# A change to a kernel

A Trainium2 kernel in raw Bass. Each change is traced through the code before it is run; then its result is given, and at the end why.

## The inputs

From the reference program:

~~~python
kernel_name = 'mk_prb_d1_jaxref_r4_d8c6cd'
~~~

The reference program's inputs, by name, type and shape:

~~~text
L0_attn_x: float32 [8, 1024, 256]
L0_attn_in_proj_w: float32 [1160, 256]
L0_attn_conv_w: float32 [640, 4]
L0_attn_conv_b: float32 [640]
L0_attn_dt_bias: float32 [8]
L0_attn_lambda_base: float32 [8, 32]
L0_attn_theta_base: float32 [8, 32]
L0_attn_theta_w1: float32 [256, 48]
L0_attn_theta_w2: float32 [48, 256]
L0_attn_viscosity_eta: float32 [8, 32]
L0_attn_D: float32 [8]
L0_attn_norm_w: float32 [512]
L0_attn_out_proj_w: float32 [256, 512]
L0_ffn_router_w: float32 [256, 8]
L0_ffn_router_b: float32 [8]
L0_ffn_expert_w: float32 [8, 256, 256]
L0_ffn_expert_b: float32 [8, 256]
~~~

## The kernel

This version passes the check below. Parts that the changes do not touch are left out, as marked.

~~~python
import concourse.bass as bass
from concourse import mybir
from contextlib import ExitStack
import math
F32 = mybir.dt.float32
I32 = mybir.dt.int32
ALU = mybir.AluOpType
ACT = mybir.ActivationFunctionType
AX_X = mybir.AxisListType.X
P = 128
BATCH, SEQ, D_MODEL = 8, 1024, 256
TOKENS = BATCH * SEQ
KT = D_MODEL // P
D_INNER, HEADS, HEADDIM, NBLK, LORA, D_CONV = 512, 8, 64, 32, 48, 4
PAIRS = HEADS // 2
TILES = TOKENS // P
EXPERTS = 8
SLOT_TILES = TILES + EXPERTS
SLOTS = SLOT_TILES * P
MT = 256
TPM = MT // P
CH = 64
CPT, CPM = P // CH, MT // CH
MPS = SEQ // MT
MACROS = TOKENS // MT
XBC_T = 5
GROUP = 4
LN_EPS, RMS_EPS = 1e-5, 1e-5
ROUND = 1.5 * 2.0 ** 23
TWO_PI = 2.0 * math.pi
MAX_DECAY = 60.0
LEVELS = int(math.log2(CH))
TRIG = TWO_PI * (1.0 - 2.0 ** -22)
# ... lines 34 to 38 left out
CONST_W = _at
# ... lines 40 to 43 left out
COLS_W = _at
def mixer_and_experts(nc, x, const, halvings, cols, w_in, w_small, w_lora1, w_lora2, w_out, rows, w_exp, b_exp, out):
    ctx = ExitStack()
    with ctx:
        def sb(name, shape, dt=F32):
            return ctx.enter_context(nc.sbuf_tensor(name, shape, dt))
        def sem(name):
            return ctx.enter_context(nc.semaphore(name))
        def scratch(name, shape):
            return nc.dram_tensor(name, shape, F32, kind="Internal").ap()
# ... lines 54 to 73 left out
            def __init__(self, name, width):
                self.t, self.width, self.at = sb(name, [P, width]), width, 0
            def again(self):
                self.at = 0
            def take(self, *dims):
                n = math.prod(dims)
                assert self.at + n <= self.width
                v = self.t[:, self.at:self.at + n]
                self.at += n
                if len(dims) == 2:
                    v = v.rearrange("p (a b) -> p a b", a=dims[0])
                if len(dims) == 3:
                    v = v.rearrange("p (a b c) -> p a b c", a=dims[0], b=dims[1])
                return v
# ... lines 88 to 90 left out
        pst = [ctx.enter_context(nc.psum_tensor(f"ps{n}", [P, 2, 512], F32)) for n in range(4)]
        def bank(n):
            return pst[n // 2][:, n % 2, :]
        def k(name):
            a, w = CONST[name]
            return cst[:, a:a + w]
        def c(name, n=0, w=1):
            a = COLS[name][0] + n
            return col[:, a:a + w]
# ... lines 100 to 111 left out
        N_WEIGHTS = 9
# ... lines 113 to 120 left out
        GROUPS = TILES // GROUP
        HALF = GROUPS // 2
        GT = GROUP * P
# ... lines 124 to 223 left out
        TE = TILES * EXPERTS
# ... lines 225 to 239 left out
        def over(v, *shape):
            return v.broadcast_to([P, *shape])
# ... lines 242 to 256 left out
                def step(ins):
                    done[0] += 1
                    ins.then_inc(rv, 1)
                    dve.wait_ge(rv, done[0])
# ... lines 261 to 333 left out
                nc.tensor.matmul(bank(3), k("before"), flat, start=True, stop=True).then_inc(rp, 1)
# ... lines 335 to 341 left out
            def _(pool):
                pool.wait_ge(rv, 34)
                for t in range(TILES):
                    pool.indirect_dma_start(table_d, bass.IndirectOffsetOnAxis(ap=slot_of[:, t:t + 1], axis=0), xn_all[:, t, :], None).then_inc(scattered, 16)
                pool.wait_ge(scattered, 16 * TILES)
# ... lines 347 to 352 left out
        E_HALF = SLOT_TILES // GROUP // 2
# ... lines 354 to 357 left out
            def _(sp):
                with sp.Fori(0, E_HALF) as i:
                    for b in range(2):
                        sp.wait_ge(e_turned[b], i)
                        sp.dma_start(e_in[b], table_d[bass.ds((2 * i + b) * GT, GT), :].rearrange("(t p) d -> p t d", p=P)).then_inc(e_loaded[b], 16)
# ... lines 363 to 402 left out
                            e = dve.value_load(tile_expert[0:1, bass.ds((2 * i + b) * GROUP + t, 1)], min_val=0, max_val=EXPERTS - 1)
                            nc.vector.tensor_tensor(e_out[b][:, t, :], e_Y[b][:, t // 2, (t % 2) * D_MODEL:(t % 2 + 1) * D_MODEL],
                                                    b8[:, bass.ds(e, 1), :].rearrange("p o d -> p (o d)"), ALU.add).then_inc(e_added[b], 1)
        r_tokens.again(), r_route.again(), r_tiles.again(), r_expw.again()
        theta, lam, decay, phase, frac, whole, wave, eneg = (r_tokens.take(PAIRS, MT) for _ in range(8))
        quad = whole
        wave_dec, quad_dec, quad_grow = theta, lam, phase
        rep = r_expw.take(6, MT)
        c_in = [r_tokens.take(PAIRS, MT) for _ in range(2)]
        c_own = [r_tokens.take(PAIRS, MT) for _ in range(2)]
        grow = [r_tokens.take(PAIRS, MT) for _ in range(2)]
        b_up = [r_tokens.take(PAIRS, MT) for _ in range(2)]
        z_gate = [r_route.take(PAIRS, MT) for _ in range(2)]
# ... lines 416 to 478 left out
        REPS = 4
        def expand(v, *shape):
            return v.broadcast_to([v.shape[0], *shape])
        def two_ago(m, halved, per):
            if halved:
                return per * m
            return per * (m - 1) if not (isinstance(m, int) and m == 0) else 0
        def reference(v, ch, level):
            half = CH >> (level + 1)
            blocks = v[:, :, ch * P:(ch + 1) * P].rearrange("p q (n w) -> p q n w", w=2 * half)
            return [blocks[:, q] for q in range(PAIRS)], [blocks[:, q, :, half - 1:half].broadcast_to([P, P // (2 * half), 2 * half]) for q in range(PAIRS)]
# ... lines 490 to 511 left out
            def load_x(i, j, ch):
                t = (MPS * i + j) * TPM + ch
                n = MPS * i + j
                sp.wait_ge(s["xplus"], TPM * n)
                sp.dma_start(x_tile[ch][:, :], x[bass.ds(t * P, P), :]).then_inc(x_loaded[ch], 16)
            def store(i, j, ch):
                t = (MPS * i + j) * TPM + ch
                sp.wait_ge(s["final"], t + 1)
                sp.dma_start(out[bass.ds(t * P, P), :], o_tile[ch][:, :]).then_inc(o_stored[ch], 16)
            def body(i, js, last):
                for j in js:
                    left = MPS - 1 - j if last else MPS
                    for ch in range(TPM):
                        load_x(i, j, ch)
                    if left >= 3:
                        load(i, j + 3)
                    store(i, j, 0)
                    if left >= 2:
                        replicate(i, j + 2)
                    store(i, j, 1)
# ... lines 532 to 549 left out
                with sp.Fori(0, BATCH - 1) as i:
                    body(i, range(MPS), False)
                body(BATCH - 1, range(MPS), True)
            for ch in range(TPM):
                sp.wait_ge(o_stored[ch], 16 * MACROS)
        def tensor_mixer(pe, halved):
            epos = grow[1] if halved else decay
            def parity(j):
                return 0 if halved else j % 2
            def project(dst, n, b):
                for kt in range(KT):
                    last = nc.tensor.matmul(dst, win[:, kt, n * P:(n + 1) * P], xn_in[b][:, kt, :], start=(kt == 0), stop=(kt == KT - 1))
                return last
            def front_x(i, j):
                m, n, b = MPS * i + j, 2 * i + j // 2, j % 2
                pe.wait_ge(xn_loaded[b], 16 * n + 16)
                pe.wait_ge(s["zevac"], 2 * m)
                project(bank_a[:, 0:MT], 0, b)
                project(bank_a[:, MT:], 1, b).then_inc(s["xproj"], 1)
                project(bank_b[:, 0:MT], 2, b)
                project(bank_b[:, MT:], 3, b).then_inc(s["xproj"], 1)
                pe.wait_ge(s["xevac"], 3 * m + 1)
                project(bank_a[:, 0:MT], 4, b)
                for kt in range(KT):
                    last = nc.tensor.matmul(bank_a[0:LORA, MT:], wl1[:, kt, :], xn_in[b][:, kt, :], start=(kt == 0), stop=(kt == KT - 1))
                last.then_inc(s["xproj"], 1)
            def front_theta(i, j):
                m = MPS * i + j
                pe.wait_ge(s["xevac"], 3 * m + 3)
                for q in range(PAIRS):
                    dst = (bank_b, bank_a)[q // 2][:, (q % 2) * MT:(q % 2 + 1) * MT]
                    last = nc.tensor.matmul(dst, wl2[:, q * P:(q + 1) * P], hidden[:, :], start=True, stop=True)
                    if q % 2:
                        last.then_inc(s["thproj"], 1)
            def front_z(i, j):
                m, b = MPS * i + j, j % 2
                for h, dst in enumerate((bank_b, bank_a)):
                    pe.wait_ge(s["clipped"], 2 * m + h + 1)
                    project(dst[:, 0:MT], XBC_T + 2 * h, b)
                    project(dst[:, MT:], XBC_T + 2 * h + 1, b).then_inc(s["zproj"], 1)
# ... lines 590 to 601 left out
            def back_scores(i, j, ch, turned=1):
                m, b, t = MPS * i + j, parity(j), (MPS * i + j) * TPM + ch
                here = slice(ch * P, (ch + 1) * P)
                pe.wait_ge(s["bup"], 4 * (m + 1))
                pe.wait_ge(s["xdt"], TPM * (m + turned))
                pe.wait_ge(s["bevac"], t)
                for q in range(PAIRS):
                    last = nc.tensor.transpose(bank_t[:, q * P:(q + 1) * P], b_up[b][:, q, here], ident)
                last.then_inc(s["bturned"], 1)
                pe.wait_ge(s["cown"], m + 1)
                if halved:
                    for level in range(LEVELS + 1):
                        ln, lb = LEVELS * t + level, level % 2
                        pe.wait_ge(s["lmasked"], 2 * ((LEVELS + 1) * t + level))
                        if level < LEVELS:
                            pe.wait_ge(s["lbdec"], ln + 1)
                            pe.wait_ge(s["lcdec"], ln + 1)
                        for e in range(2):
                            part = slice(e * HEADDIM, (e + 1) * HEADDIM)
                            for q in range(PAIRS):
                                lhs, rhs = (level_b[lb][part, q, :], level_c[lb][part, q, :]) if level < LEVELS else (wave[part, q, here], c_own[b][part, q, here])
                                last = nc.tensor.matmul(bank_s[:, e, q * P:(q + 1) * P], lhs, rhs, start=True, stop=True)
                            last.then_inc(s["lscored"], 1)
                    return
                pe.wait_ge(s["grown"], m + 1)
                pe.wait_ge(s["masked"], 2 * t)
                for q in range(PAIRS):
                    for e in range(2):
                        part = slice(e * HEADDIM, (e + 1) * HEADDIM)
                        last = nc.tensor.matmul(bank_s[:, e, q * P:(q + 1) * P], grow[b][part, q, here], c_own[b][part, q, here], start=True, stop=True)
                        if q == PAIRS - 1:
                            last.then_inc(s["scored"], 1)
            def back_update(i, j, ch, c):
                b, t = parity(j), (MPS * i + j) * TPM + ch
                u, rows_c = CPT * t + c, slice(c * CH, (c + 1) * CH)
                pe.wait_ge(s["bevac"], t + 1)
                pe.wait_ge(s["stated"], 2 * u)
                for q in range(PAIRS):
                    last = nc.tensor.matmul(bank_u[:, q * P:(q + 1) * P], b_tok[ch][rows_c, q, :], x_dt[j % 2][rows_c, ch, q * P:(q + 1) * P], start=True, stop=True)
                last.then_inc(s["upd"], 1)
            def back_y(i, j, ch):
                b, t = parity(j), (MPS * i + j) * TPM + ch
                pe.wait_ge(s["masked"], 2 * t + 2)
                pe.wait_ge(s["cin"], MPS * i + j + 1)
                pe.wait_ge(s["gated"], t)
                pe.wait_ge(s["statein"], CPT * t + 1)
                for q in range(PAIRS):
                    dst = bank_y[:, q * P:(q + 1) * P]
                    for e in range(2):
                        nc.tensor.matmul(dst[e * HEADDIM:(e + 1) * HEADDIM, :], x_dt[j % 2][:, ch, q * P + e * HEADDIM:q * P + (e + 1) * HEADDIM],
                                         att[ch][:, e * PAIRS + q, :], start=True, stop=False, skip_group_check=True)
                    for n in range(CPT):
                        here = slice(n * CH, (n + 1) * CH)
                        last = nc.tensor.matmul(dst[:, here], state_in[n][:, q, :], c_in[b][:, q, ch * P + n * CH:ch * P + (n + 1) * CH],
                                                start=False, stop=True, skip_group_check=True)
                last.then_inc(s["yout"], 1)
            def back_out(i, j, ch):
                t = (MPS * i + j) * TPM + ch
                pe.wait_ge(s["gsum"], t + 1)
                pe.wait_ge(s["final"], t)
                for q in range(PAIRS):
                    nc.tensor.matmul(bank_o[:, 0:D_MODEL], g[ch][:, q, :], wout[:, q, :], start=(q == 0), stop=(q == PAIRS - 1))
                pe.wait_ge(s["squared"], t + 1)
                for q in range(PAIRS):
                    last = nc.tensor.matmul(bank_o[:, D_MODEL:D_MODEL + 1], gsq[:, q, :], k("ones")[:, 0:1], start=(q == 0), stop=(q == PAIRS - 1))
                last.then_inc(s["oproj"], 1)
            def body(i, js, last):
                for j in js:
                    left = MPS - 1 - j if last else MPS
                    if left >= 1:
                        front_z(i, j + 1)
                    back_scores(i, j, 0)
                    back_update(i, j, 0, 0)
                    if left >= 1:
                        front_turn(i, j + 1)
                    if left >= 2:
                        front_x(i, j + 2)
                    back_update(i, j, 0, 1)
                    back_scores(i, j, 1, 2 if left >= 1 else 1)
                    back_y(i, j, 0)
                    back_update(i, j, 1, 0)
                    if left >= 2:
                        front_theta(i, j + 2)
                    back_out(i, j, 0)
                    back_update(i, j, 1, 1)
                    back_y(i, j, 1)
                    back_out(i, j, 1)
            pe.wait_ge(m_ready, 2)
            if halved:
                with pe.Fori(0, BATCH) as i:
                    for j in range(MPS):
# ... lines 693 to 712 left out
        def scalar_mixer(act, halved):
            epos = grow[1] if halved else decay
            def parity(j):
                return 0 if halved else j % 2
            def front_x(i, j):
                m, b = MPS * i + j, j % 2
                act.wait_ge(s["convd"], 15 * m)
                act.wait_ge(s["halo"], m)
                for n, (dst, w) in enumerate(((bank_a, 2), (bank_b, 2), (bank_a, 1))):
                    act.wait_ge(s["xproj"], 3 * m + n + 1)
                    src = dst[:, 0:w * MT].rearrange("p (n t) -> p n t", n=w)
                    nc.scalar.activation(x_pre[b][:, 2 * n:2 * n + w, D_CONV - 1:], src, ACT.Copy)
                    for d in range(w):
                        ct = 2 * n + d
                        last = nc.scalar.activation(conv[:, ct, :], src[:, d, :], ACT.Identity, bias=c("conv_b", ct),
                                                    scale=c("conv_w", ct * D_CONV + D_CONV - 1))
                    if n == 2:
                        act.wait_ge(s["thproj"], 2 * m)
                        last = nc.scalar.activation(hidden[0:LORA, :], bank_a[0:LORA, MT:], ACT.Tanh)
                    last.then_inc(s["xevac"], 1)
# ... lines 733 to 737 left out
                    act.wait_ge(s["zproj"], 2 * m + h + 1)
                    nc.scalar.activation(z_gate[b][:, 2 * h:2 * h + 2, :], src.rearrange("p (n t) -> p n t", n=2), ACT.Silu).then_inc(s["zevac"], 1)
            def front_lambda(i, j):
                m = MPS * i + j
                act.wait_ge(s["clipped"], 2 * m + 2)
                act.wait_ge(s["rsum"], 4 * m)
                act.wait_ge(s["cquad"], m)
                act.wait_ge(s["cown"], m)
                nc.scalar.activation(lam, theta, ACT.Square, scale=TWO_PI).then_inc(s["lamsq"], 1)
                act.wait_ge(s["lamsq"], m + 1)
                for q in range(PAIRS):
                    last = nc.scalar.activation(lam[:, q, :], lam[:, q, :], ACT.Identity, bias=c("lb", q), scale=c("eta", q))
                last.then_inc(s["lamd"], 1)
            def front_silu(i, j):
# ... lines 752 to 757 left out
            def front_skip(i, j):
                m, b = MPS * i + j, j % 2
                act.wait_ge(s["silu"], m + 1)
                act.wait_ge(s["gsum"], two_ago(m, halved, TPM))
                for q in range(PAIRS):
                    last = nc.scalar.activation(x_skip[b][:, q, :], xbc[:, q, :], ACT.Copy, scale=c("D", q))
                last.then_inc(s["xd"], 1)
            def front_trig(i, j):
                m = MPS * i + j
                act.wait_ge(s["fracd"], m + 1)
                act.wait_ge(s["grown"], m)
                act.wait_ge(s["wavedec"], m)
                act.wait_ge(s["quadgrow"], m)
                act.wait_ge(s["quaddec"], m)
                if halved:
                    act.wait_ge(s["dwave"], m)
                    act.wait_ge(s["cown"], m)
                    act.wait_ge(s["lscored"], 2 * (LEVELS + 1) * TPM * m)
                nc.scalar.activation(quad, frac, ACT.Abs).then_inc(s["fabs"], 1)
                nc.scalar.activation(wave, frac, ACT.Sin, scale=TRIG)
                act.wait_ge(s["fabs"], m + 1)
                nc.scalar.activation(quad, quad, ACT.Sin, scale=-TRIG, bias=k("halfpi")).then_inc(s["trig"], 1)
            def front_exp(i, j):
                m = MPS * i + j
                act.wait_ge(s["rsum"], 4 * (m + 1))
                act.wait_ge(s["wavedec"], m)
                act.wait_ge(s["quaddec"], m)
                act.wait_ge(s["cquad"], m)
                act.wait_ge(s["cin"], m)
                act.wait_ge(s["headdec"], m)
                if halved:
                    act.wait_ge(s["stated"], 2 * CPM * m)
                nc.scalar.activation(eneg, decay, ACT.Exp, scale=-1.0)
                nc.scalar.activation(end_dec[:, :, :], decay.rearrange("p q (c t) -> p c q t", c=CPM)[:, :, :, CH - 1], ACT.Exp, scale=-1.0).then_inc(s["negd"], 1)
                if halved:
                    act.wait_ge(s["tail"], m + 1)
                    nc.scalar.activation(epos, epos, ACT.Exp).then_inc(s["expd"], 1)
                else:
                    act.wait_ge(s["negd"], m + 1)
                    nc.scalar.activation(epos, decay, ACT.Exp).then_inc(s["expd"], 1)
            def back_b(i, j, ch):
                t = (MPS * i + j) * TPM + ch
                act.wait_ge(s["bturned"], t + 1)
                act.wait_ge(s["upd"], CPT * (t - 1 if ch else t))
                nc.scalar.activation(b_tok[ch].rearrange("p q s -> p (q s)"), bank_t, ACT.Copy).then_inc(s["bevac"], 1)
            def back_levels(i, j, ch):
                t = (MPS * i + j) * TPM + ch
                for level in range(LEVELS):
                    act.wait_ge(s["signed"], LEVELS * t + level + 1)
                    nc.scalar.activation(level_e[level % 2], level_e[level % 2], ACT.Exp).then_inc(s["lexpd"], 1)
            def back_square(i, j, ch):
                t = (MPS * i + j) * TPM + ch
                act.wait_ge(s["gsum"], t + 1)
                act.wait_ge(s["oproj"], t)
                nc.scalar.activation(gsq, g[ch], ACT.Square).then_inc(s["squared"], 1)
            def body(i, js, last):
                for j in js:
                    left = MPS - 1 - j if last else MPS
                    if left >= 1:
                        front_trig(i, j + 1)
                        front_z(i, j + 1)
                    back_b(i, j, 0)
                    if left >= 1:
                        front_skip(i, j + 1)
                        front_exp(i, j + 1)
                    if left >= 2:
                        front_x(i, j + 2)
                    back_b(i, j, 1)
                    if left >= 2:
                        front_lambda(i, j + 2)
                    back_square(i, j, 0)
                    if left >= 2:
                        front_silu(i, j + 2)
                    back_square(i, j, 1)
# ... lines 832 to 856 left out
                front_silu(0, 1)
                with act.Fori(0, BATCH - 1) as i:
                    body(i, range(MPS), False)
                body(BATCH - 1, range(MPS), True)
        def vector_mixer(dve, halved):
            epos = grow[1] if halved else decay
            def parity(j):
                return 0 if halved else j % 2
            def front_halo(i, j):
                m, b = MPS * i + j, j % 2
                dst = x_pre[b][:, :, 0:D_CONV - 1]
                if j % MPS == 0:
                    nc.vector.memset(dst, 0.0).then_inc(s["halo"], 1)
                else:
                    dve.wait_ge(s["xevac"], 3 * m)
                    nc.vector.tensor_copy(dst, x_pre[1 - b][:, :, MT:]).then_inc(s["halo"], 1)
            def front_conv(i, j):
                m, b = MPS * i + j, j % 2
                dve.wait_ge(s["xevac"], 3 * m + 3)
                dve.wait_ge(s["halo"], m + 1)
                for tap in range(D_CONV - 1):
                    for ct in range(XBC_T):
                        if tap:
                            dve.wait_ge(s["convd"], 15 * m + (tap - 1) * XBC_T + ct + 1)
                        nc.vector.scalar_tensor_tensor(conv[:, ct, :], x_pre[b][:, ct, tap:tap + MT], c("conv_w", ct * D_CONV + tap),
                                                       conv[:, ct, :], ALU.mult, ALU.add).then_inc(s["convd"], 1)
            def front_clip(i, j):
                m = MPS * i + j
                dve.wait_ge(s["lamsq"], m)
                dve.wait_ge(s["psum"], 4 * m)
                dve.wait_ge(s["cwave"], m)
                dve.wait_ge(s["dwave"], m)
                for h, src in enumerate((bank_b, bank_a)):
                    dve.wait_ge(s["thproj"], 2 * m + h + 1)
                    nc.vector.tensor_scalar(theta[:, 2 * h:2 * h + 2, :], src.rearrange("p (n t) -> p n t", n=2), 0.25, -0.25,
                                            ALU.min, ALU.max).then_inc(s["clipped"], 1)
            def front_sums(i, j):
                m = MPS * i + j
                dve.wait_ge(s["lamdt"], m + 1)
                dve.wait_ge(s["expd"], m)
                dve.wait_ge(s["grown"], m)
                dve.wait_ge(s["quadgrow"], m)
                for q in range(PAIRS):
                    nc.vector.tensor_tensor_scan(decay[:, q, :], k("restart"), lam[:, q, :], 0.0, ALU.mult, ALU.add).then_inc(s["rsum"], 1)
                dve.wait_ge(s["angle"], m + 1)
                dve.wait_ge(s["fracd"], m)
                dve.wait_ge(s["bup"], 4 * m)
                for q in range(PAIRS):
                    start = k("quarter") if j % MPS == 0 else frac[:, q, MT - 1:MT]
                    nc.vector.tensor_tensor_scan(phase[:, q, :], expand(k("ones")[:, 0:1], MT), theta[:, q, :], start, ALU.mult, ALU.add).then_inc(s["psum"], 1)
                dve.wait_ge(s["psum"], 4 * (m + 1))
                dve.wait_ge(s["quadgrow"], m)
                dve.wait_ge(s["quaddec"], m)
                nc.vector.tensor_scalar(whole, phase, ROUND, -ROUND, ALU.add, ALU.add).then_inc(s["rounded"], 1)
            def front_xdt(i, j):
                m, b = MPS * i + j, j % 2
                dve.wait_ge(s["upd"], two_ago(m, halved, CPM))
                dve.wait_ge(s["yout"], two_ago(m, halved, TPM))
                for ch in range(TPM):
                    dve.wait_ge(s["xturned"], TPM * m + ch + 1)
                    dt_col = dt_tok[:, bass.ds(m * TPM + ch, 1), :].rearrange("p o h -> p (o h)")[:, :, None]
                    nc.vector.tensor_tensor(x_dt[b][:, ch, :].rearrange("p (h d) -> p h d", h=HEADS), bank_t.rearrange("p (h d) -> p h d", h=HEADS),
                                            dt_col.broadcast_to([P, HEADS, HEADDIM]), ALU.mult).then_inc(s["xdt"], 1)
            def front_bc(i, j):
                m, b = MPS * i + j, parity(j)
                both = [P, PAIRS, MT]
                if halved:
                    by_chunk = [v.rearrange("p q (c t) -> p (q c) t", c=CPM) for v in (epos, decay)]
                    dve.wait_ge(s["quadgrow"], m)
                    dve.wait_ge(s["rsum"], 4 * (m + 1))
                    nc.vector.tensor_tensor(by_chunk[0], by_chunk[1], by_chunk[1][:, :, CH - 1:CH].broadcast_to([P, PAIRS * CPM, CH]), ALU.subtract).then_inc(s["tail"], 1)
                dve.wait_ge(s["trig"], m + 1)
                dve.wait_ge(s["expd"], m + 1)
                dve.wait_ge(s["yout"], two_ago(m, halved, TPM))
                nc.vector.tensor_tensor(grow[b], wave, epos, ALU.mult).then_inc(s["grown"], 1)
                dve.wait_ge(s["psum"], 4 * (m + 1))
                nc.vector.tensor_tensor(wave_dec, wave, eneg, ALU.mult).then_inc(s["wavedec"], 1)
                dve.wait_ge(s["repd"], 16 * REPS * (m + 1))
                dve.wait_ge(s["wavedec"], m + 1)
                nc.vector.tensor_tensor(c_in[b], rep[:, 2:3, :].broadcast_to(both), wave_dec, ALU.mult).then_inc(s["cwave"], 1)
                dve.wait_ge(s["cb"], 4 * (m + 1))
                nc.vector.tensor_tensor(c_own[b], rep[:, 4:5, :].broadcast_to(both), wave if halved else wave_dec, ALU.mult).then_inc(s["dwave"], 1)
            def front_sum(i, j):
                m, b = MPS * i + j, parity(j)
                dve.wait_ge(s["grown"], m + 1)
                dve.wait_ge(s["bquad"], m + 1)
                for c in range(CPM):
                    here = slice(c * CH, (c + 1) * CH)
                    nc.vector.scalar_tensor_tensor(b_up[b][:, :, here], grow[b][:, :, here], rep[:, 0, (c + 1) * CH - 1:(c + 1) * CH], quad_grow[:, :, here],
                                                   ALU.mult, ALU.subtract).then_inc(s["bup"], 1)
                dve.wait_ge(s["cquad"], m + 1)
                dve.wait_ge(s["cwave"], m + 1)
                nc.vector.tensor_tensor(c_in[b], c_in[b], eneg, ALU.add).then_inc(s["cin"], 1)
                dve.wait_ge(s["dquad"], m + 1)
                dve.wait_ge(s["dwave"], m + 1)
                nc.vector.tensor_tensor(c_own[b], c_own[b], quad if halved else quad_dec, ALU.add).then_inc(s["cown"], 1)
            def back_levels(i, j, ch):
                m, t = MPS * i + j, (MPS * i + j) * TPM + ch
                here = slice(ch * P, (ch + 1) * P)
                over_pairs = [P, PAIRS, P]
                dve.wait_ge(s["cown"], m + 1)
                def apart(level):
                    ln, dst = LEVELS * t + level, level_e[level % 2]
# ... lines 960 to 969 left out
                    dve.wait_ge(s["apart"], ln + 1)
                    nc.vector.tensor_tensor(dst, dst, level_signs[:, level:level + 1, :].broadcast_to(over_pairs), ALU.mult).then_inc(s["signed"], 1)
                def add(level):
                    ln = (LEVELS + 1) * t + level
# ... lines 974 to 989 left out
                for level in range(LEVELS + 1):
                    if level + 1 < LEVELS:
                        apart(level + 1)
                    if level < LEVELS:
                        dve.wait_ge(s["lexpd"], LEVELS * t + level + 1)
                        if level >= 2:
                            dve.wait_ge(s["lscored"], 2 * ((LEVELS + 1) * t + level - 1))
                        nc.vector.tensor_tensor(level_c[level % 2], c_own[0][:, :, here], level_e[level % 2], ALU.mult).then_inc(s["lcdec"], 1)
                    add(level)
            def back_mask(i, j, ch):
                t = (MPS * i + j) * TPM + ch
                dve.wait_ge(s["yout"], t - 1 if ch else t)
                for h in range(2):
                    dve.wait_ge(s["scored"], 2 * t + h + 1)
                    nc.vector.tensor_tensor(att[ch][:, 4 * h:4 * h + 4, :], bank_s[:, h, :].rearrange("p (h t) -> p h t", h=4),
                                            k("causal")[:, None, :].broadcast_to([P, 4, P]), ALU.mult).then_inc(s["masked"], 1)
            def back_state(i, j, ch, c):
                u = ((MPS * i + j) * TPM + ch) * CPT + c
                dve.wait_ge(s["upd"], u + 1)
                dve.wait_ge(s["statein"], u)
                for e in range(2):
                    part = slice(e * HEADDIM, (e + 1) * HEADDIM)
                    new = bank_u[part, :].rearrange("p (q d) -> p q d", q=PAIRS)[:, :, part]
                    if halved:
                        for q in range(PAIRS):
                            last = nc.vector.scalar_tensor_tensor(state[part, q, :], state_in[c][part, q, part], end_dec[part, ch * CPT + c, q:q + 1], new[:, q, :], ALU.mult, ALU.add)
                    else:
                        last = nc.vector.tensor_tensor(state[part, :, :], new, state_in[c][part, :, part], ALU.add)
                    last.then_inc(s["stated"], 1)
            def back_gate(i, j, ch):
                b, t = j % 2, (MPS * i + j) * TPM + ch
                here = slice(ch * P, (ch + 1) * P)
                dve.wait_ge(s["yout"], t + 1)
                dve.wait_ge(s["oproj"], t - 1 if ch else t)
                dve.wait_ge(s["squared"], t - 1 if ch else t)
                nc.vector.tensor_tensor(g[ch], bank_y.rearrange("p (q t) -> p q t", q=PAIRS), z_gate[b][:, :, here], ALU.mult).then_inc(s["gated"], 1)
                dve.wait_ge(s["gated"], t + 1)
                nc.vector.tensor_tensor(g[ch], g[ch], x_skip[b][:, :, here], ALU.add).then_inc(s["gsum"], 1)
            def back_final(i, j, ch):
                n, t = MPS * i + j, (MPS * i + j) * TPM + ch
                dve.wait_ge(x_loaded[ch], 16 * n + 16)
                dve.wait_ge(e_loaded2[ch], 16 * n + 16)
                gate_col = gate[:, bass.ds(t, 1)]
                nc.vector.scalar_tensor_tensor(x_tile[ch][:, :], e_tile[ch][:, :], gate_col, x_tile[ch][:, :], ALU.mult, ALU.add).then_inc(s["xplus"], 1)
                dve.wait_ge(s["oproj"], t + 1)
                nc.vector.tensor_scalar(ms[ch][:, :], bank_o[:, D_MODEL:D_MODEL + 1], 1.0 / D_INNER, RMS_EPS, ALU.mult, ALU.add).then_inc(s["meansq"], 1)
                dve.wait_ge(s["rmsd"], t + 1)
                dve.wait_ge(s["xplus"], t + 1)
                dve.wait_ge(o_stored[ch], 16 * n)
                nc.vector.scalar_tensor_tensor(o_tile[ch][:, :], bank_o[:, 0:D_MODEL], rms[ch][:, :], x_tile[ch][:, :], ALU.mult, ALU.add).then_inc(s["final"], 1)
            def body(i, js, last):
                for j in js:
                    left = MPS - 1 - j if last else MPS
                    back_mask(i, j, 0)
                    back_state(i, j, 0, 0)
                    if left >= 1:
                        front_xdt(i, j + 1)
                        front_bc(i, j + 1)
                    back_state(i, j, 0, 1)
                    back_mask(i, j, 1)
                    if left >= 2:
                        front_halo(i, j + 2)
                        front_conv(i, j + 2)
                    back_gate(i, j, 0)
                    back_state(i, j, 1, 0)
                    if left >= 1:
                        front_sum(i, j + 1)
                    if left >= 2:
                        front_clip(i, j + 2)
                    back_final(i, j, 0)
                    back_state(i, j, 1, 1)
                    back_gate(i, j, 1)
                    if left >= 2:
                        front_sums(i, j + 2)
                    back_final(i, j, 1)
            nc.vector.memset(hidden[32:LORA + 1, :], 1.0).then_inc(m_ready, 1)
            nc.vector.memset(state_in[0][:, :, :], 0.0).then_inc(m_zero, 1)
            nc.vector.memset(state_in[1][:, :, :], 0.0).then_inc(m_zero, 1)
            if halved:
                dve.wait_ge(table_in, 32)
                with dve.Fori(0, BATCH) as i:
                    for j in range(MPS):
# ... lines 1072 to 1077 left out
                        front_sum(i, j)
                        for ch in range(TPM):
                            back_levels(i, j, ch)
                            for part in range(CPT):
                                back_state(i, j, ch, part)
                            back_gate(i, j, ch)
                            back_final(i, j, ch)
            else:
                front_halo(0, 0)
                front_clip(0, 0)
                front_conv(0, 0)
                front_sums(0, 0)
                front_xdt(0, 0)
# ... lines 1091 to 1095 left out
                front_sums(0, 1)
                with dve.Fori(0, BATCH - 1) as i:
                    body(i, range(MPS), False)
                body(BATCH - 1, range(MPS), True)
        def gpsimd_mixer(pool, halved):
            epos = grow[1] if halved else decay
            def parity(j):
                return 0 if halved else j % 2
            def front_dt(i, j):
                m, n, b = MPS * i + j, 2 * i + j // 2, j % 2
                pool.wait_ge(dt_loaded[b], 32 * (n + 1))
                pool.wait_ge(s["lamsq"], m + 1)
                nc.gpsimd.tensor_tensor(theta, theta, dt_in[b], ALU.mult).then_inc(s["angle"], 1)
                pool.wait_ge(s["lamd"], m + 1)
                nc.gpsimd.tensor_tensor(lam, lam, dt_in[b], ALU.mult).then_inc(s["lamdt"], 1)
            def front_frac(i, j):
                m = MPS * i + j
                pool.wait_ge(s["rounded"], m + 1)
                pool.wait_ge(s["trig"], m)
                nc.gpsimd.tensor_tensor(frac, phase, whole, ALU.subtract).then_inc(s["fracd"], 1)
            def front_head(i, j):
                m, b = MPS * i + j, j % 2
                shape = [P, CPM * PAIRS, 2]
                pool.wait_ge(s["negd"], m + 1)
                nc.gpsimd.tensor_tensor(head_dec[b][:, :, :].rearrange("p c (q e) -> p (c q) e", e=2), end_dec[:, :, :].rearrange("p c q -> p (c q)")[:, :, None].broadcast_to(shape),
                                        k("ownhead")[:, None, :].broadcast_to(shape), ALU.mult).then_inc(s["headdec"], 1)
            def front_skip(i, j):
                m, b = MPS * i + j, j % 2
                pool.wait_ge(s["zevac"], 2 * m + 2)
                pool.wait_ge(s["xd"], m + 1)
                nc.gpsimd.tensor_tensor(x_skip[b], x_skip[b], z_gate[b], ALU.mult).then_inc(s["xskip"], 1)
            def front_cb(i, j):
                m = MPS * i + j
                b_both, c_re, c_im, re, im = rep[:, 0:2, :], rep[:, 2:3, :], rep[:, 3:4, :], rep[:, 4, :], rep[:, 5, :]
                pool.wait_ge(s["repd"], 16 * REPS * (m + 1))
                pool.wait_ge(s["cown"], m)
                nc.gpsimd.tensor_tensor(rep[:, 4:6, :], c_re.broadcast_to([P, 2, MT]), b_both, ALU.mult).then_inc(s["cb"], 1)
                nc.gpsimd.tensor_tensor(cb_part, c_im.broadcast_to([P, 2, MT]), b_both, ALU.mult).then_inc(s["cb"], 1)
                pool.wait_ge(s["cb"], 4 * m + 2)
                nc.gpsimd.tensor_tensor(re, re, cb_part[:, 1, :], ALU.subtract).then_inc(s["cb"], 1)
                nc.gpsimd.tensor_tensor(im, im, cb_part[:, 0, :], ALU.add).then_inc(s["cb"], 1)
            def front_bc(i, j):
                m = MPS * i + j
                pool.wait_ge(s["trig"], m + 1)
                pool.wait_ge(s["expd"], m + 1)
                nc.gpsimd.tensor_tensor(quad_grow, quad, epos, ALU.mult).then_inc(s["quadgrow"], 1)
                pool.wait_ge(s["rsum"], 4 * (m + 1))
                nc.gpsimd.tensor_tensor(quad_dec, quad, eneg, ALU.mult).then_inc(s["quaddec"], 1)
            def front_products(i, j):
                m = MPS * i + j
                both = [P, PAIRS, MT]
                b_ends = rep[:, 1, :].rearrange("p (c t) -> p c t", c=CPM)[:, None, :, CH - 1:CH]
                by_chunk = quad_grow.rearrange("p q (c t) -> p q c t", c=CPM)
                pool.wait_ge(s["quadgrow"], m + 1)
                nc.gpsimd.tensor_tensor(by_chunk, by_chunk, b_ends.broadcast_to([P, PAIRS, CPM, CH]), ALU.mult).then_inc(s["bquad"], 1)
                pool.wait_ge(s["quaddec"], m + 1)
                pool.wait_ge(s["wavedec"], m + 1)
                nc.gpsimd.tensor_tensor(eneg, rep[:, 3:4, :].broadcast_to(both), quad_dec, ALU.mult).then_inc(s["cquad"], 1)
                pool.wait_ge(s["cquad"], m + 1)
                pool.wait_ge(s["cb"], 4 * (m + 1))
                v = quad if halved else quad_dec
                nc.gpsimd.tensor_tensor(v, rep[:, 5:6, :].broadcast_to(both), v, ALU.mult).then_inc(s["dquad"], 1)
            def back_levels(i, j, ch):
# ... lines 1159 to 1162 left out
                for level in range(LEVELS):
                    pool.wait_ge(s["lexpd"], LEVELS * t + level + 1)
                    pool.wait_ge(s["lscored"], 2 * ((LEVELS + 1) * t + max(level - 1, 0)))
                    nc.gpsimd.tensor_tensor(level_b[level % 2], wave[:, :, here], level_e[level % 2], ALU.mult).then_inc(s["lbdec"], 1)
            def back_state(i, j, ch, c):
                b, u = j % 2, ((MPS * i + j) * TPM + ch) * CPT + c
                pool.wait_ge(s["stated"], 2 * u + 2)
                if c:
                    pool.wait_ge(s["yout"], (MPS * i + j) * TPM + ch + 1)
                else:
                    pool.wait_ge(s["yout"], (MPS * i + j) * TPM + ch)
                shape = [P, PAIRS, 2, HEADDIM]
                dst = state_in[1 - c][:, :, :].rearrange("p q (e d) -> p q e d", e=2)
                if j == MPS - 1 and ch == TPM - 1 and c == CPT - 1:
                    by = zero_dec[:, :]
                elif halved:
                    by = None
                else:
                    by = head_dec[b][:, ch * CPT + c, :]
                own = k("ownhead")[:, None, :, None] if by is None else by.rearrange("p (q e) -> p q e", e=2)[:, :, :, None]
                nc.gpsimd.tensor_tensor(dst, state[:, :, None, :].broadcast_to(shape), own.broadcast_to(shape), ALU.mult).then_inc(s["statein"], 1)
            def back_gather(i, j, ch):
                n, t = MPS * i + j, (MPS * i + j) * TPM + ch
                pool.wait_ge(s["xplus"], TPM * n)
                pool.wait_ge(e_loaded2[ch], 16 * n)
                pool.sem_inc(passed, 1)
                nc.gpsimd.tensor_copy(e_index[ch][:, :], slot_of[:, bass.ds(t, 1)]).then_inc(s["eidx"], 1)
                pool.wait_ge(s["eidx"], t + 1)
                pool.sem_inc(passed, 1)
                pool.indirect_dma_start(e_tile[ch][:, :], None, expert_d, bass.IndirectOffsetOnAxis(ap=e_index[ch][:, :], axis=0)).then_inc(e_loaded2[ch], 16)
            def back_rms(i, j, ch):
                t = (MPS * i + j) * TPM + ch
                pool.wait_ge(s["meansq"], t + 1)
                pool.wait_ge(s["final"], t)
                nc.gpsimd.tensor_tensor(rms[ch][:, :], ms[ch][:, :], k("minushalf")[:, 0:1], ALU.pow).then_inc(s["rmsd"], 1)
            def body(i, js, last):
                for j in js:
                    left = MPS - 1 - j if last else MPS
                    back_gather(i, j, 0)
                    back_gather(i, j, 1)
                    if left >= 1:
                        front_cb(i, j + 1)
                    back_state(i, j, 0, 0)
                    if left >= 1:
                        front_head(i, j + 1)
                        front_bc(i, j + 1)
                    back_state(i, j, 0, 1)
                    if left >= 1:
                        front_products(i, j + 1)
                    back_state(i, j, 1, 0)
                    if left >= 1:
                        front_skip(i, j + 1)
                    back_rms(i, j, 0)
                    if left >= 2:
                        front_dt(i, j + 2)
                    back_state(i, j, 1, 1)
                    if left >= 2:
                        front_frac(i, j + 2)
                    back_rms(i, j, 1)
            pool.wait_ge(m_zero, 2)
            nc.gpsimd.memset(zero_dec[:, :], 0.0).then_inc(m_ready, 1)
            pool.wait_ge(m_ready, 2)
            if halved:
                with pool.Fori(0, BATCH) as i:
                    for j in range(MPS):
# ... lines 1228 to 1255 left out
            def _(sp):
                chunks_halved = sp.value_load(halve[0:1, 0:1], min_val=0, max_val=1)
                with sp.If(chunks_halved == 0):
                    sync_mixer(sp, False)
                with sp.If(chunks_halved != 0):
                    sync_mixer(sp, True)
            @block.tensor
            def _(pe):
                chunks_halved = pe.value_load(halve[0:1, 0:1], min_val=0, max_val=1)
                with pe.If(chunks_halved == 0):
                    tensor_mixer(pe, False)
                with pe.If(chunks_halved != 0):
                    tensor_mixer(pe, True)
            @block.scalar
            def _(act):
                chunks_halved = act.value_load(halve[0:1, 0:1], min_val=0, max_val=1)
                with act.If(chunks_halved == 0):
                    scalar_mixer(act, False)
                with act.If(chunks_halved != 0):
                    scalar_mixer(act, True)
            @block.vector
            def _(dve):
                chunks_halved = dve.value_load(halve[0:1, 0:1], min_val=0, max_val=1)
                with dve.If(chunks_halved == 0):
                    vector_mixer(dve, False)
                with dve.If(chunks_halved != 0):
                    vector_mixer(dve, True)
            @block.gpsimd
            def _(pool):
                chunks_halved = pool.value_load(halve[0:1, 0:1], min_val=0, max_val=1)
                with pool.If(chunks_halved == 0):
                    gpsimd_mixer(pool, False)
                with pool.If(chunks_halved != 0):
                    gpsimd_mixer(pool, True)
_OUT = (BATCH, SEQ, D_MODEL)
def kernel(**inputs):
# ... lines 1292 to 1296 left out
    def put(name, v):
        const[:, CONST[name][0]:CONST[name][0] + CONST[name][1]] = v
# ... lines 1299 to 1319 left out
    def by_tile(v):
        return np.moveaxis(v.reshape(-1, P, *v.shape[1:]), 0, 1)
# ... lines 1322 to 1326 left out
    def spread(v):
        return np.broadcast_to(v.reshape(PAIRS, 2, 1, NBLK), (PAIRS, 2, 2, NBLK)).reshape(PAIRS, P).T
# ... lines 1329 to 1343 left out
    aps = [nc.dram_tensor(n, v.shape, mybir.dt.from_np(v.dtype), kind="ExternalInput").ap() for n, v in arrays.items()]
    out = nc.dram_tensor("out", (TOKENS, D_MODEL), F32, kind="ExternalOutput").ap()
# ... lines 1346 to 1349 left out
~~~

## The check

Each version is built for the chip and then run in the instruction-level simulator with its race detector on. The run must end, and the outputs must be finite and agree with the reference within bounds. A version can fail by a data race, a semaphore race, a deadlock, NaN or inf, wrong values, a read of memory that it has not written, or a refusal by the build. The simulator fills memory that was never written with NaN and refuses most reads of bytes that still belong to an earlier tile.

## Change 1, to the kernel above

~~~diff
--- before.py
+++ after.py
@@ -677,13 +677,13 @@
                     if left >= 2:
                         front_x(i, j + 2)
                     back_update(i, j, 0, 1)
+                    if left >= 2:
+                        front_theta(i, j + 2)
                     back_scores(i, j, 1, 2 if left >= 1 else 1)
                     back_y(i, j, 0)
                     back_update(i, j, 1, 0)
-                    if left >= 2:
-                        front_theta(i, j + 2)
+                    back_update(i, j, 1, 1)
                     back_out(i, j, 0)
-                    back_update(i, j, 1, 1)
                     back_y(i, j, 1)
                     back_out(i, j, 1)
             pe.wait_ge(m_ready, 2)
@@ -934,10 +934,11 @@
                 dve.wait_ge(s["repd"], 16 * REPS * (m + 1))
                 dve.wait_ge(s["wavedec"], m + 1)
                 nc.vector.tensor_tensor(c_in[b], rep[:, 2:3, :].broadcast_to(both), wave_dec, ALU.mult).then_inc(s["cwave"], 1)
-                dve.wait_ge(s["cb"], 4 * (m + 1))
-                nc.vector.tensor_tensor(c_own[b], rep[:, 4:5, :].broadcast_to(both), wave if halved else wave_dec, ALU.mult).then_inc(s["dwave"], 1)
             def front_sum(i, j):
                 m, b = MPS * i + j, parity(j)
+                dve.wait_ge(s["cb"], 4 * (m + 1))
+                dve.wait_ge(s["wavedec"], m + 1)
+                nc.vector.tensor_tensor(c_own[b], rep[:, 4:5, :].broadcast_to([P, PAIRS, MT]), wave if halved else wave_dec, ALU.mult).then_inc(s["dwave"], 1)
                 dve.wait_ge(s["grown"], m + 1)
                 dve.wait_ge(s["bquad"], m + 1)
                 for c in range(CPM):
@@ -1025,14 +1026,17 @@
                 nc.vector.tensor_tensor(g[ch], bank_y.rearrange("p (q t) -> p q t", q=PAIRS), z_gate[b][:, :, here], ALU.mult).then_inc(s["gated"], 1)
                 dve.wait_ge(s["gated"], t + 1)
                 nc.vector.tensor_tensor(g[ch], g[ch], x_skip[b][:, :, here], ALU.add).then_inc(s["gsum"], 1)
-            def back_final(i, j, ch):
+            def back_ms(i, j, ch):
                 n, t = MPS * i + j, (MPS * i + j) * TPM + ch
                 dve.wait_ge(x_loaded[ch], 16 * n + 16)
                 dve.wait_ge(e_loaded2[ch], 16 * n + 16)
                 gate_col = gate[:, bass.ds(t, 1)]
                 nc.vector.scalar_tensor_tensor(x_tile[ch][:, :], e_tile[ch][:, :], gate_col, x_tile[ch][:, :], ALU.mult, ALU.add).then_inc(s["xplus"], 1)
                 dve.wait_ge(s["oproj"], t + 1)
+                dve.wait_ge(s["rmsd"], t - 1 if ch else t)
                 nc.vector.tensor_scalar(ms[ch][:, :], bank_o[:, D_MODEL:D_MODEL + 1], 1.0 / D_INNER, RMS_EPS, ALU.mult, ALU.add).then_inc(s["meansq"], 1)
+            def back_final(i, j, ch):
+                n, t = MPS * i + j, (MPS * i + j) * TPM + ch
                 dve.wait_ge(s["rmsd"], t + 1)
                 dve.wait_ge(s["xplus"], t + 1)
                 dve.wait_ge(o_stored[ch], 16 * n)
@@ -1046,21 +1050,23 @@
                         front_xdt(i, j + 1)
                         front_bc(i, j + 1)
                     back_state(i, j, 0, 1)
+                    if left >= 2:
+                        front_clip(i, j + 2)
                     back_mask(i, j, 1)
-                    if left >= 2:
-                        front_halo(i, j + 2)
-                        front_conv(i, j + 2)
                     back_gate(i, j, 0)
                     back_state(i, j, 1, 0)
                     if left >= 1:
                         front_sum(i, j + 1)
                     if left >= 2:
-                        front_clip(i, j + 2)
+                        front_halo(i, j + 2)
+                        front_conv(i, j + 2)
+                    back_state(i, j, 1, 1)
+                    back_ms(i, j, 0)
+                    back_gate(i, j, 1)
                     back_final(i, j, 0)
-                    back_state(i, j, 1, 1)
-                    back_gate(i, j, 1)
                     if left >= 2:
                         front_sums(i, j + 2)
+                    back_ms(i, j, 1)
                     back_final(i, j, 1)
             nc.vector.memset(hidden[32:LORA + 1, :], 1.0).then_inc(m_ready, 1)
             nc.vector.memset(state_in[0][:, :, :], 0.0).then_inc(m_zero, 1)
@@ -1081,6 +1087,7 @@
                             for part in range(CPT):
                                 back_state(i, j, ch, part)
                             back_gate(i, j, ch)
+                            back_ms(i, j, ch)
                             back_final(i, j, ch)
             else:
                 front_halo(0, 0)
@@ -1198,26 +1205,25 @@
             def body(i, js, last):
                 for j in js:
                     left = MPS - 1 - j if last else MPS
-                    back_gather(i, j, 0)
-                    back_gather(i, j, 1)
-                    if left >= 1:
-                        front_cb(i, j + 1)
                     back_state(i, j, 0, 0)
                     if left >= 1:
                         front_head(i, j + 1)
                         front_bc(i, j + 1)
                     back_state(i, j, 0, 1)
                     if left >= 1:
+                        front_cb(i, j + 1)
                         front_products(i, j + 1)
                     back_state(i, j, 1, 0)
+                    if left >= 2:
+                        front_dt(i, j + 2)
+                    back_rms(i, j, 0)
+                    back_state(i, j, 1, 1)
                     if left >= 1:
                         front_skip(i, j + 1)
-                    back_rms(i, j, 0)
-                    if left >= 2:
-                        front_dt(i, j + 2)
-                    back_state(i, j, 1, 1)
                     if left >= 2:
                         front_frac(i, j + 2)
+                    back_gather(i, j, 0)
+                    back_gather(i, j, 1)
                     back_rms(i, j, 1)
             pool.wait_ge(m_zero, 2)
             nc.gpsimd.memset(zero_dec[:, :], 0.0).then_inc(m_ready, 1)
~~~

### Trace

1. The hunks, in order.
   - PE `body`: `front_theta(j+2)` (bank_b, bank_a; `thproj`) moves before `back_scores(…, 1)`, and `back_update(…, 1, 1)` moves before `back_out(…, 0)` (bank_u; `upd`).
   - DVE `front_bc` / `front_sum`: the `c_own` product, with its `cb` wait and `dwave` increment, moves into `front_sum`, with a `wavedec` wait.
   - `back_final` is split into `back_ms` (x_tile, ms; `xplus`, `meansq`) and `back_final` (o_tile; `final`), and an `rmsd` wait is added.
   - DVE `body`: `front_clip(j+2)` moves ahead of `back_mask(…, 1)`. Halo and conv move after `front_sum`. `back_ms` and `back_final` are re-placed.
   - DVE halved loop: `back_ms` is added before `back_final`.
   - Pool `body`: both gathers go from the front to just before `back_rms(…, 1)`; `front_cb`, `front_dt` and `front_skip` are shifted.

2. PE hunk, trip i=0, j=0. `front_theta(0,2)` has m=2 and waits `xevac` >= 9. ACT's `front_x(0,2)` comes after `back_b(…, 0)` and needs `convd` >= 30 and `halo` >= 2, all from macros 0 and 1. It also needs `thproj` >= 4, from theta of macros 0 and 1. None of these depends on PE's second scores. `front_theta` therefore has no cycle of its own. The earlier `back_update(…, 1, 1)` waits `stated` >= 2u with u=3, that is 6. DVE's `back_state(…, 1, 0)` supplies it once `back_gate(…, 0)` has passed, and that gate needs only `yout`, issued earlier. The PE order closes.

3. `c_own` move: does the operand survive until the later read? In the ordinary path `wave_dec` is `theta`. It is rewritten by `front_clip`, which holds `dve.wait_ge(s["dwave"], m)`. The bytes are protected by that wait. What remains is whether the wait can be met in the new order.

4. DVE `body` at i=0, j=0 runs `back_mask(0)`, `back_state(0,0)`, `front_xdt(0,1)`, `front_bc(0,1)`, `back_state(0,1)`, then `front_clip(0,2)`. Here m=2, so the waits ahead of its loop are:
   - `lamsq` >= 2
   - `psum` >= 8
   - `cwave` >= 2
   - `dwave` >= 2

   `cwave` reaches 2 through `front_bc(0,1)`. `dwave` now has one increment site, inside `front_sum`. The prologue can give the increment for macro 0. Macro 1's comes from `front_sum(0,1)`, which this body calls after `back_mask(…, 1)`, `back_gate(…, 0)` and `back_state(…, 1, 0)`, all later in the same DVE stream than the clip. `dwave` stands at 1 and the wait asks for 2. No other engine increments `dwave`. DVE stops for ever.

5. Could the left-out prologue lines between `front_xdt(0, 0)` and `front_sums(0, 1)` supply a second `dwave`? That would need `front_sum(0,1)` there, although the body issues `front_sum` for macro j+1 starting at 1. An extra call would raise `cown`, `cin` and `bup` one macro early. It would also precede `front_bc(0,1)`, which supplies `wavedec` >= 2 and is called by the body, so `front_sum`'s own `wavedec` wait, which stands ahead of the `dwave` increment, could not be met. A second increment is excluded. If the prologue places its clip before `front_sum(0,0)`, the same self-wait is met even earlier, at `dwave` >= 1.

6. The middle trip, had it been reached: n=10 asks `dwave` >= 12 with 11 issued. The last macros have `left` < 2 and skip the clip. The first trip already decides.

7. Pool hunk. `back_rms(0,0,0)` waits `meansq` >= 1. DVE's `back_ms(0,0,0)` first waits `e_loaded2[0]` >= 16. That increment comes from `pool.indirect_dma_start(e_tile[ch]…)` in `back_gather(0,0,0)`, now behind `back_rms(0,0,0)` on the same Pool stream. Pool waits on DVE and DVE waits on Pool: a second, independent cycle. A prologue gather for n=0 cannot be seen in the left-out lines, but the body also gathers n=0 and waits on exact multiples. One prologue gather would be repeated by the body rather than shift it, so the cycle is at best moved.

8. The `back_ms` wait `rmsd` >= t-1 for ch=1 is `rmsd` >= 2n; for ch=0, t is 2n. Both concern earlier tiles and are satisfiable. `back_final(0)` waits `rmsd` >= 2n+1, from `back_rms(…, 0)`.

9. `front_cb(1)` now comes after `back_state(…, 0, 1)`. It waits `cown` >= 1, from the prologue. Its product `rep[:, 4:6]` is read later by `c_own`, behind `cb` >= 8. `front_skip(1)` now comes after `back_state(…, 1, 1)`, and its first reader is `back_gate` of the next macro. Its `gsum` gives no order against `xskip`, but that reader lies beyond the stall.

10. Which branch runs depends on `halve`, set in left-out lines. The halved loop is per macro, with `front_sum(i, j)` before the next macro's clip, so it does not show step 4's cycle. The ordinary branch (`chunks_halved == 0`) is the one all the body reordering targets, and the forecast takes it to run.

11. Ranking: the DVE self-wait on `dwave` in the first body trip is certain on every schedule and comes before the Pool/DVE gather cycle. Up to that point the moved accesses have their waits. The version is expected to hang, with DVE at `front_clip(0,2)`.

Verdict before the run: it deadlocks (chance of passing: 2 in 100).

### Result

The version deadlocked.

~~~text
DeadlockException: Deadlock detected!
simulate(): machine quiescent with 21 timeline(s) still parked — deadlock:
  Core 0: DVE waits for an instruction of its own.
  The program has branches, so an instruction said to be still to come may never run.
  Core 0: DVE is stuck at I-12794 (FusedRegOps, just before kernel.py:891): dwave (Sem176) is 1 and must be >= 2. DVE I-6772 (TensorTensor, kernel.py:941) would add 1, but comes 15 instructions after this wait, on the same engine; 10 more instructions would add to it.
  Core 0: PL is stuck at I-10924 (EventSemaphore, just before kernel.py:1190): stated (Sem184) is 4 and must be >= 6. DVE I-6684 (TensorTensor, kernel.py:1018) adds 1 on each pass of its loop, and DVE is stuck in that loop at I-12794; 95 more instructions would add to it.
  Core 0: SP is stuck at I-1458 (DMACopy, kernel.py:520): final (Sem183) is 0 and must be >= 1. DVE I-6871 (TensorScalarPtr, kernel.py:1043) would add 1, but comes 68 instructions after I-12794, where DVE is stuck; 23 more instructions would add to it.
  Core 0: PE is stuck at I-2204 (Matmult, kernel.py:640): stated (Sem184) is 4 and must be >= 6. DVE I-6684 (T
~~~

## Trying a fix

Step 4 found it: `front_clip` at line 891 wants `dwave` >= 2, has 1, and line 941 follows on DVE. Returning `c_own` would make DVE await the delayed `front_cb`, so the clip moves. Step 7's gather cycle also needs `back_gather(i, j, 0)` before `back_rms(i, j, 0)`.

~~~diff
--- before.py
+++ after.py
@@ -1051,6 +1051,4 @@
                         front_bc(i, j + 1)
                     back_state(i, j, 0, 1)
-                    if left >= 2:
-                        front_clip(i, j + 2)
                     back_mask(i, j, 1)
                     back_gate(i, j, 0)
@@ -1059,4 +1057,5 @@
                         front_sum(i, j + 1)
                     if left >= 2:
+                        front_clip(i, j + 2)
                         front_halo(i, j + 2)
                         front_conv(i, j + 2)
@@ -1217,4 +1216,5 @@
                     if left >= 2:
                         front_dt(i, j + 2)
+                    back_gather(i, j, 0)
                     back_rms(i, j, 0)
                     back_state(i, j, 1, 1)
@@ -1223,5 +1223,4 @@
                     if left >= 2:
                         front_frac(i, j + 2)
-                    back_gather(i, j, 0)
                     back_gather(i, j, 1)
                     back_rms(i, j, 1)
~~~

`front_sum(0,1)` now brings `dwave` to 2 before the clip, and the clip still precedes `back_ms(…, 0)`, whose `oproj` depends on `front_lambda` through ACT. Gather 0 precedes its consumer; gather 1 needs only `front_frac`, whose `front_sums` precedes `back_ms(…, 1)`. The remaining risk is the later `front_skip`: `back_gate` shows no `xskip` wait, though `rmsd` of a later Pool instruction still lies between. A pass is likely. Chance of passing: 80 in 100.

The patched version passed the check.

The run confirms that both cycles are gone; it was not made on a chip. The patch cures them, giving up the clip's early place, and gather 0's late one in part; neither pair of edits ran alone. The forecast's "gather 1 needs only `front_frac`" is inexact: its waits are `xplus`, `e_loaded2[1]` and `eidx`, while `front_frac` merely precedes it. `back_gate` still shows no `xskip` wait; its order comes from `back_final(…, 1)`, which waits for the `rmsd` of a `back_rms` that follows `front_skip` on Pool.

## Why change 1 failed

The rule comes from code and message: an in-order stream cannot pass a wait that only its own later instruction meets. Before the change `front_bc(0,1)` raised `dwave` ahead of the clip, and both gathers opened Pool's `body`. The `dwave` wait also guards `theta`, the storage of `wave_dec`. A chip would hang too: the Trainium skill on debugging hangs names unsatisfiable semaphore waits as a cause.

The trace in hindsight. Step 4 decided it, with the right wait and values. Step 5 argued about left-out prologue lines; the message settles it. Step 10 took the ordinary branch on a guess, and spoke of a halved clip that is not printed; the stop in the reordered `body` confirms the branch only. Step 7's cycle did not show in the first run, since Pool had stopped earlier; the patched version puts gather 0 ahead of `back_rms(i, j, 0)`, so no run shows that cycle alone. Step 7's aside on a prologue gather is false: the waits ask for at least a count, so one extra gather would keep `e_loaded2` one gather ahead and remove the cycle, not move it. Step 9 left `x_skip` against `back_gate` open; the patched version keeps that `front_skip` placement and passes the check.

To carry over. When an increment moves into another helper or helper calls are reordered on one engine, compute each wait in the moved helpers, beginning with the first loop pass, and check that the increments it needs from that same engine precede it in the engine's stream. Then follow the waits across engines. If the wait guards a shared buffer, it can go only where something else orders the read before the overwrite, or where the operand lives elsewhere.
